# A change to a kernel

A Trainium2 kernel in raw Bass. Each change is traced through the code before it is run; then its result is given, and at the end why.

## The inputs

From the reference program:

~~~python
kernel_name = 'mk_adj_preln_d2_adj_r2_b007f1'
~~~

The reference program's inputs, by name, type and shape:

~~~text
x: float32 [64, 128, 128]
adj: float32 [128, 128]
L0_gnn_Wg0: float32 [128, 128]
L0_gnn_bg0: float32 [128]
L0_gnn_Wg1: float32 [128, 128]
L0_gnn_bg1: float32 [128]
L0_gnn_Wih: float32 [4, 512, 128]
L0_gnn_Whh: float32 [4, 512, 128]
L0_gnn_bih: float32 [4, 512]
L0_gnn_bhh: float32 [4, 512]
L1_gnn_W: float32 [3, 128, 128]
L1_gnn_bias: float32 [128]
~~~

## The kernel

This version passes the check below. Parts that the changes do not touch are left out, as marked.

~~~python
from collections import namedtuple
from contextlib import ExitStack
import concourse.bass as bass
from concourse import mybir
F32 = mybir.dt.float32
F32R = mybir.dt.float32r
ALU = mybir.AluOpType
ACT = mybir.ActivationFunctionType
B, T, D = 64, 128, 128
G = 16
GROUPS = B // G
HB = G // 2
STREAMS = 2
PACK = 512 // T
QUARTERS = 4
HBANKS = HB // PACK
EPS = 1e-5
PARTS = 3
SIDES = 2
QUADS = G // PACK
HALF = PACK // 2
END_PIECES = ((0, 2), (2, 3), (3, 4))
I, F, C, O = range(4)
FIRST_STEP = (I, C, O)
LATER_STEP = (I, C, F, O)
F_READ = LATER_STEP.index(F) + 1
SKIPS = (1, 2, 3, 4)
def lstm_units():
    units = []
    for p in SKIPS:
        chunks = max(1, (T // p) * HB // 512)
        nw = (T // p) // chunks
        for c in range(chunks):
            for j in range(p):
                for s in range(STREAMS):
                    units.append((p, s, j, c * nw, nw, FIRST_STEP if j == 0 else LATER_STEP))
    return units
UNITS = lstm_units()
GATES_BEFORE = [sum(len(u[5]) for u in UNITS[:k]) for k in range(len(UNITS) + 1)]
GATES = GATES_BEFORE[-1]
def ends_last_skip(k):
    p, s, j = UNITS[k][:3]
    return p == SKIPS[-1] and j == p - 1
STEPS_OF = [2 if u[5] == FIRST_STEP else 3 if ends_last_skip(k) else 4 for k, u in enumerate(UNITS)]
STEPS_BEFORE = [sum(STEPS_OF[:k]) for k in range(len(UNITS) + 1)]
STEPS = STEPS_BEFORE[-1]
def last_unit(k, s):
    return next((n for n in range(k - 1, -1, -1) if UNITS[n][1] == s), None)
LAST_OF = [last_unit(len(UNITS), s) for s in range(STREAMS)]
LOWS = len(UNITS) - STREAMS
WARM = 16
TURN, VALUE, SUM, FORGET = "turn", "value", "sum", "forget"
Piece = namedtuple("Piece", ["what", "n", "s", "after"])
Plan = namedtuple("Plan", [
    "at",
    "f_after",
    "quads",
    "between",
    "mid",
    "late",
])
FILL = {4: 6, 9: 6}
LOW, OWN, ADD, CENTRE, SHIFT = "low", "own", "add", "centre", "shift"
LAST = QUADS - 1
ON_SCALAR = QUADS // 2
START = {(1, 1): (Piece(TURN, 0, 1, None),), (1, 3): (Piece(SUM, -1, 0, None),),
         (2, 2): (Piece(VALUE, 0, 1, (TURN, 0)),), (3, 0): (Piece(VALUE, 1, 0, (SUM, -1)),),
         (3, 2): (Piece(VALUE, 2, 1, (VALUE, 0)),), (4, 0): (Piece(VALUE, 3, 0, (VALUE, 1)),),
         (4, 1): (Piece(TURN, 1, 1, (VALUE, 2)),), (4, 3): (Piece(SUM, 0, 0, (VALUE, 3)),),
         (5, 1): (Piece(VALUE, 4, 1, (TURN, 1)),), (6, 1): (Piece(VALUE, 5, 1, (VALUE, 4)),),
         (6, 3): (Piece(VALUE, 6, 1, (VALUE, 5)),), (7, 3): (Piece(VALUE, 7, 0, (FORGET, 6)),),
         (8, 0): (Piece(TURN, 2, 0, (VALUE, 7)),), (8, 3): (Piece(SUM, 1, 1, (FORGET, 7)),),
         (9, 3): (Piece(VALUE, 8, 0, (TURN, 2)),), (10, 3): (Piece(VALUE, 9, 1, (SUM, 1)),),
         (11, 3): (Piece(VALUE, 10, 0, (FORGET, 10)),), (12, 3): (Piece(VALUE, 11, 1, (FORGET, 11)),),
         (13, 3): (Piece(TURN, 3, 0, (FORGET, 12)),), (14, 3): (Piece(SUM, 2, 1, (FORGET, 13)),)}
START_F = {6: (SUM, 0), 7: (VALUE, 6), 10: (VALUE, 8), 11: (VALUE, 9), 12: (VALUE, 10), 13: (VALUE, 11)}
START_BETWEEN = {0: ((LOW, 0),), 1: ((ADD, -1),), 14: ((ADD, 2),)}
START_MID = {0: ((OWN, -1),), 4: ((LOW, 1),), 5: ((ADD, 0),), 7: ((OWN, 1),), 8: ((LOW, 2),),
             9: ((ADD, 1),), 12: ((OWN, 2),), 13: ((LOW, 3),)}
START_LATE = {4: ((OWN, 0),), 5: ((CENTRE, 2), (SHIFT, 0)), 6: ((SHIFT, 1), (SHIFT, 2))}
STEADY = Plan(
    at={**START, (15, 1): (Piece(VALUE, 12, 0, (TURN, 3)),), (16, 3): (Piece(VALUE, 13, 1, (SUM, 2)),),
        (17, 3): (Piece(VALUE, 14, 0, (FORGET, 16)),), (18, 3): (Piece(VALUE, 15, 1, (FORGET, 17)),)},
    f_after={**START_F, 16: (VALUE, 12), 17: (VALUE, 13), 18: (VALUE, 14), 19: (VALUE, 15)},
    quads=QUADS, between=START_BETWEEN, mid=START_MID, late={**START_LATE, 9: ((CENTRE, 3), (SHIFT, 3))})
LATE = Plan(at=START, f_after={**START_F, 16: (TURN, 3), 17: (SUM, 2)}, quads=LAST,
            between=START_BETWEEN, mid=START_MID, late={**START_LATE, 9: ((CENTRE, 3), (SHIFT, 3))})
PLANS = (None,) + (GROUPS - 2) * (STEADY,) + (LATE,)
def on_pool(g, q):
    return g == GROUPS - 1 and q < ON_SCALAR
def shifts_to(g, q):
    return QUADS * g + q + 1 - (ON_SCALAR if g == GROUPS - 1 else 0)
def present(g, n):
    return g > 0 or n >= 0
POOL_SKIPS = 3
LATE_HIGH_AT = {6: ("wi",), 7: ("wh",), 16: ("wl",)}
LATE_LOW_AT = {7: ("wi",), 9: ("wh",), 18: ("wl",)}
LATE_ORDER = ("wi", "wh", "wl")
CELL_EARLY = (1, 2, 15)
FIRST_CELL_EARLY = (1, 2, 3, 15)
IN_HALVES = (7, 13)
LN_STATS_AT = {3: range(0, 3), 5: range(3, 5), 6: range(5, 9), 10: range(9, 12), 11: range(12, G)}
LN_COMBINE_AT = 11
LN_APPLY_AT = {12: (0, 1), 16: (2, 3, 4), 17: (5, 6, 7), 18: (8, 9, 10), 19: (11, 12, 13), 20: (14, 15)}
FIRST_STATS_AT = {4: range(0, 3), 5: range(3, 6), 6: range(6, 8), 8: (8,), 9: (9,), 10: (10,), 11: range(11, 14),
                  12: range(14, G)}
FIRST_COMBINE_AT = {6: 0, 14: 1}
FIRST_APPLY_AT = {7: (0, 1), 8: (2, 3), 9: (4, 5), 10: (6, 7), 16: (8, 9), 17: (10, 11), 18: (12, 13), 19: (14, 15)}
FIRST_RELU_AT = {12: 0, 20: 1}
FIRST_U_AT = 15
LN_RELU_AT = {18: 0, 20: 1}
def program(nc, x_tbd, adj_t, adj_diag, wg0, bg0_col, wg1, bg1, wih_t, whh_t, bih_t, bhh_t, w_l1, bias, out_tbd):
    with ExitStack() as ctx:
        def sb(name, shape, dt=F32):
            return ctx.enter_context(nc.sbuf_tensor(name, shape, dt))
        def sem(name):
            return ctx.enter_context(nc.semaphore(name))
        X = sb("X", [T, B, D])
        H0 = sb("H0", [T, G, D])
        H3 = sb("H3", [T, G, D])
        HTH = sb("HTH", [128, 2, PACK * T], F32R)
        HTL = sb("HTL", [128, 2, PACK * T], F32R)
        U = sb("U", [128, STREAMS, HB * T])
        Z = sb("Z", [128, STREAMS, HB * T])
        Y = sb("Y", [T, STREAMS, HB * D])
        HH = sb("HH", [128, STREAMS, T, HB], F32R)
        HL = sb("HL", [128, STREAMS, T, HB], F32R)
        HF = sb("HF", [128, STREAMS, HB // 2, T, 2])
        SH = sb("SH", [128, STREAMS, 512], F32R)
        SL = sb("SL", [128, STREAMS, 512], F32R)
        GT = sb("GT", [128, STREAMS, 4, 512])
        CS = sb("CS", [128, STREAMS, 512])
        IC = sb("IC", [128, STREAMS, 512])
        TC = sb("TC", [128, STREAMS, 512])
        HT = sb("HT", [128, STREAMS, 512])
        WI = sb("WI", [D, 4, 4 * D])
        WH = sb("WH", [D, 3, 4 * D])
        WIH = sb("WIH", [D, 4, 4 * D], F32R)
        WIL = sb("WIL", [D, 4, 4 * D], F32R)
        WHH = sb("WHH", [D, 3, 4 * D], F32R)
        WHL = sb("WHL", [D, 3, 4 * D], F32R)
        ADJ = sb("ADJ", [T, T])
        ADJ2 = sb("ADJ2", [T, SIDES, T])
        DIAG = sb("DIAG", [T, 1])
# ... lines 145 to 147 left out
        WLH = sb("WLH", [D, PARTS, D], F32R)
        WLL = sb("WLL", [D, PARTS, D], F32R)
# ... lines 150 to 152 left out
        BIAS = sb("BIAS", [T, D])
        BI = sb("BI", [D, 16])
        BH = sb("BH", [D, 16])
        BG = sb("BG", [D, 16])
        ONES = sb("ONES", [T, D])
        IDENT = sb("IDENT", [128, 128])
# ... lines 159 to 165 left out
        LN = sb("LN", [T, 5, G])
        VE2 = sb("VE2", [T, G])
        RS2 = sb("RS2", [T, G])
        NHALF = sb("NHALF", [T, G])
        PS = ctx.enter_context(nc.psum_tensor("PS", [128, 8, 512], F32))
# ... lines 171 to 199 left out
        y_sb = sem("y_sb")
        out_ready = sem("out_ready")
        v_mm = sem("v_mm")
        h_high = sem("h_high")
        h_low = sem("h_low")
        gate_mm = sem("gate_mm")
        gate_act = sem("gate_act")
        lstm_step = sem("lstm_step")
        half_cell = sem("half_cell")
        half_tanh = sem("half_tanh")
        half_high = sem("half_high")
        half_forgot = sem("half_forgot")
        cell_ready = sem("cell_ready")
        tanh_ready = sem("tanh_ready")
        h_out = sem("h_out")
        t_mm = sem("t_mm")
        x2_ready = sem("x2_ready")
        bn2 = sem("bn2")
        var2 = sem("var2")
        rs2 = sem("rs2")
        pool_shifted = sem("pool_shifted")
        turned_up = sem("turned_up")
        centred = sem("centred")
        turn_mm = sem("turn_mm")
        turn_high = sem("turn_high")
        turn_low = sem("turn_low")
        value_mm = sem("value_mm")
        value_sb = sem("value_sb")
        own_ready = sem("own_ready")
        shifted_x = sem("shifted_x")
        out_mm = sem("out_mm")
        stored = sem("stored")
        COMBINE = 5
        def bank(s, n):
            return PS[:, 4 * s + n, :]
        def as_batches(ap):
            return ap.rearrange("p (b t) -> p b t", b=PACK)
        def windows(h, s, p, j, w0, nw):
            first = p * w0 + j
            return h[:, s, first:first + p * (nw - 1) + 1:p, :]
        def full_windows(s, p, j, w0, nw):
            first = p * w0 + j
            return HF[:, s, :, first:first + p * (nw - 1) + 1:p, :].rearrange("p c w e -> p w c e")
        def as_pairs(ap):
            return ap.rearrange("p w (c e) -> p w c e", e=2)
        def late_parts(what):
            if what == "wi":
                return WI[:, POOL_SKIPS, :], WIH[:, POOL_SKIPS, :], WIL[:, POOL_SKIPS, :]
            if what == "wh":
                return WH[:, POOL_SKIPS - 1, :], WHH[:, POOL_SKIPS - 1, :], WHL[:, POOL_SKIPS - 1, :]
            return WL1[:, :, :], WLH[:, :, :], WLL[:, :, :]
        def values(q):
            return (WI, WH)[q % 2]
        def quad(q):
            return slice(q * PACK, (q + 1) * PACK)
        def wait_apart(eng, sem, count, met, met_count):
            count = count if isinstance(count, int) else eng.snap(count)
            eng.wait_ge(met, met_count)
            eng.wait_ge(sem, count)
        block = ctx.enter_context(nc.Block())
        @block.sync
        def _(sp):
            sp.dma_start(X[:, 0:HALF, :], x_tbd[:, 0:HALF, :]).then_inc(x_first, 16)
            for q in range(QUARTERS):
                part = slice(HALF if q == 0 else q * G // QUARTERS, (q + 1) * G // QUARTERS)
                sp.dma_start(X[:, part, :], x_tbd[:, part, :]).then_inc(x_quarter[q], 16)
                if q == 0:
                    sp.dma_start(ADJ[:, :], adj_t).then_inc(w_adj, 16)
            sp.dma_start(WG0[:, :], wg0).then_inc(w_gcn, 16)
            sp.dma_start(BG0[:, :], bg0_col).then_inc(w_gcn, 16)
            sp.dma_start(WG1[:, :], wg1).then_inc(w_gcn, 16)
            sp.dma_start(BG1[:, :], bg1.rearrange("(a n) -> a n", a=1).broadcast_to([T, D])).then_inc(w_gcn, 16)
            sp.dma_start(BI[:, :], bih_t).then_inc(w_gcn, 16)
            sp.dma_start(BH[:, :], bhh_t).then_inc(w_gcn, 16)
            sp.dma_start(WI[:, :, :], wih_t).then_inc(w_ih, 16)
            sp.dma_start(WH[:, :, :], whh_t).then_inc(w_hh, 16)
            sp.dma_start(WL1[:, :, :], w_l1).then_inc(w_late, 16)
            sp.dma_start(DIAG[:, :], adj_diag).then_inc(w_late, 16)
            sp.dma_start(BIAS[:, :], bias.rearrange("(a n) -> a n", a=1).broadcast_to([T, D])).then_inc(w_late, 16)
            for g in range(1, GROUPS):
                sp.dma_start(X[:, g * G:(g + 1) * G, :], x_tbd[:, g * G:(g + 1) * G, :]).then_inc(x_rest, 16)
            def store(i):
                for q in range(QUADS):
                    pieces = END_PIECES if i == GROUPS - 1 and q == LAST else ((0, PACK),)
                    for n, (lo, hi) in enumerate(pieces):
                        if on_pool(i, q):
                            sp.wait_ge(pool_shifted, q + 1)
                        else:
                            sp.wait_ge(shifted_x, shifts_to(i, q))
                        sp.wait_ge(out_ready, QUADS * i + q + 1 + n)
                        part = slice(i * G + q * PACK + lo, i * G + q * PACK + hi)
                        sp.dma_start(out_tbd[:, part, :], X[:, part, :]).then_inc(stored, 16)
            for i in range(GROUPS):
                store(i)
            sp.wait_ge(stored, 16 * (GROUPS * QUADS + len(END_PIECES) - 1))
        @block.gpsimd
        def _(pool):
            pool.memset(ONES[:, :], 1.0).then_inc(consts, 1)
            pool.memset(NHALF[:, :], -0.5).then_inc(consts, 1)
            pool.memset(IDENT[:, :], 0.0).then_inc(consts, 1)
            pool.wait_ge(consts, 3)
            pool.affine_select(out=IDENT[:, :], in_=IDENT[:, :], compare_op=ALU.not_equal, fill=1.0,
                               base=0, pattern=[[-1, 128]], channel_multiplier=1).then_inc(consts, 1)
            def rstd(ve, var, count, rs, done, lo, hi):
                pool.wait_ge(var, count)
                pool.tensor_tensor(rs[:, lo:hi], ve[:, lo:hi], NHALF[:, lo:hi], ALU.pow).then_inc(done, 1)
            pool.wait_ge(consts, 2)
            for q in range(QUARTERS):
                part = slice(q * G // QUARTERS, (q + 1) * G // QUARTERS)
                rstd(VE1, var1, 2 * q + 2, RS1, rs1, part.start, part.stop)
                pool.wait_ge(rs1, q + 1)
                pool.tensor_tensor(SHIFT1[:, part], MINUS1[:, part], RS1[:, part], ALU.mult).then_inc(shift1, 1)
            pool.wait_ge(consts, 4)
            pool.wait_ge(w_adj, 16)
            for k, sign in enumerate((1, -1)):
                pool.affine_select(out=ADJ2[:, k, :], in_=ADJ[:, :], compare_op=ALU.is_gt, fill=0.0,
                                   base=0, pattern=[[-sign, T]], channel_multiplier=sign).then_inc(consts, 1)
            pool.wait_ge(w_ih, 16)
            done = 0
            for p in range(POOL_SKIPS):
                pairs = [(WI[:, p, :], WIH[:, p, :], WIL[:, p, :])]
                if p:
                    pool.wait_ge(w_hh, 16)
                    pairs.append((WH[:, p - 1, :], WHH[:, p - 1, :], WHL[:, p - 1, :]))
                for w, high, low in pairs:
                    pool.tensor_copy(high, w).then_inc(split_w, 1)
                    done += 1
                    pool.wait_ge(split_w, done)
                    pool.tensor_tensor(low, w, high.bitcast(F32), ALU.subtract).then_inc(split_w, 1)
                    done += 1
            def group(i):
                if i == 0:
                    for s in range(STREAMS):
                        rstd(VE1, var1, 2 * (QUARTERS + s + 1), RS1, rs1, HB * s, HB * s + HB)
                else:
                    rstd(VE1, var1, 2 * (QUARTERS + i + 2), RS1, rs1, 0, G)
                for s in range(STREAMS):
                    if i > 0:
                        pool.wait_ge(value_sb, G * (i - 1) + HB * (s + 1))
                    rstd(VE2, var2, 2 * STREAMS * i + 2 * s + 2, RS2, rs2, HB * s, HB * s + HB)
            for i in range(GROUPS - 1):
                group(i)
            i = GROUPS - 1
            for q in range(QUADS):
                pool.wait_ge(value_sb, G * (i - 1) + PACK * (q + 1))
                rstd(VE2, var2, 2 * STREAMS * i + 2 * q + 2, RS2, rs2, PACK * q, PACK * q + PACK)
                if on_pool(i, q):
                    pool.wait_ge(w_late, 48)
                    pool.wait_ge(centred, ON_SCALAR * i + q + 1)
                    part = slice(i * G + q * PACK, i * G + (q + 1) * PACK)
                    pool.tensor_tensor(X[:, part, :], X[:, part, :],
                                       BIAS[:, :].unsqueeze(1).broadcast_to([T, PACK, D]),
                                       ALU.add).then_inc(pool_shifted, 1)
        @block.tensor
        def _(pe):
            def graph_u(s, g, batches=range(HB)):
                first = isinstance(g, int) and g == 0
                if not first:
                    pe.wait_ge(h0_ready, STREAMS * (g - 1) + s + 1)
                for n in batches:
                    if first:
                        pe.wait_ge(h0_first, HB * s + n + 1)
                    ps = bank(n // PACK, F) if g == 1 and s == 0 else bank(s, 2 + n // PACK)
                    mm = pe.matmul(as_batches(ps)[:, n % PACK, :],
                                   H0[:, s * HB + n, :], ADJ[:, :], start=True, stop=True)
                    if n % PACK == PACK - 1:
                        mm.then_inc(u_mm, 1)
            def graph_z(s, g, after_transpose):
                first = isinstance(g, int) and g == 0
                for n in range(HBANKS):
                    if first and s == 0:
                        pe.wait_ge(u_first, n + 1)
                    else:
                        pe.wait_ge(u_sb, 2 * HBANKS * g + (s - 1) * HBANKS + n + 1)
                    if after_transpose:
                        pe.wait_ge(x2_ready, 2 * HBANKS * (g - 1) + s * HBANKS + n + 1)
                    pe.matmul(bank(s, n), WG0[:, :], U[:, s, 512 * n:512 * n + 512],
                              start=True, stop=True).then_inc(z_mm, 1)
            def graph_y(s, g):
                for n in range(HB):
                    if n % PACK == 0:
                        pe.wait_ge(h1_ready, 2 * HBANKS * g + s * HBANKS + n // PACK + 1)
                    mm = pe.matmul(as_batches(bank(s, 2 + n // PACK))[:, n % PACK, :],
                                   Z[:, s, T * n:T * n + T], WG1[:, :], start=True, stop=True)
                    if n % PACK == PACK - 1:
                        mm.then_inc(y_mm, 1)
            def graph_v(s, g):
                for n in range(HB):
                    if n % PACK == 0:
                        pe.wait_ge(y_sb, 2 * HBANKS * g + s * HBANKS + n // PACK + 1)
                    mm = pe.matmul(as_batches(bank(s, n // PACK))[:, n % PACK, :],
                                   Y[:, s, D * n:D * n + D], ADJ[:, :], start=True, stop=True)
                    if n % PACK == PACK - 1:
                        mm.then_inc(v_mm, 1)
            def unit(k, i, plan):
# ... lines 395 to 409 left out
                if plan is None and k == FIRST_U_AT:
                    pe.wait_ge(gate_act, GATES * i + GATES_BEFORE[prev] + F_READ)
                    graph_u(0, i + 1)
                for m, q in enumerate(gates):
                    if plan is None and q == F and k in (FIRST_U_AT + 1, FIRST_U_AT + 2):
                        pe.wait_ge(u_sb, 2 * HBANKS * (i + 1) - HBANKS + k - FIRST_U_AT)
# ... lines 416 to 426 left out
                    dst = bank(s, q)[:, 0:n].rearrange("p (w b) -> p w b", b=HB)
                    cols = slice(q * D, q * D + D)
                    pe.matmul(dst, WIH[:, p - 1, cols], x_high, start=True, stop=False)
                    pe.matmul(dst, WIL[:, p - 1, cols], x_high, start=False, stop=False)
# ... lines 431 to 444 left out
                if j > 0:
                    pe.wait_ge(lstm_step, STEPS * i + STEPS_BEFORE[prev] + STEPS_OF[prev])
                    for q in gates:
                        if i == GROUPS - 1 and k == LAST_OF[1] and q == gates[-1]:
                            pe.wait_ge(gate_act, GATES * i + GATES_BEFORE[LAST_OF[0]] + len(LATER_STEP))
                            transpose_h(0, i, range(PACK))
                        dst = bank(s, q)[:, 0:n]
                        cols = slice(q * D, q * D + D)
                        pe.matmul(dst, WHH[:, p - 2, cols], SH[:, s, 0:n], start=False, stop=False)
                        pe.matmul(dst, WHL[:, p - 2, cols], SH[:, s, 0:n], start=False, stop=False)
# ... lines 455 to 460 left out
            def transpose_h(s, i, batches=range(HB)):
                pe.wait_ge(lstm_step, STEPS * i + STEPS_BEFORE[LAST_OF[s] + 1])
                for n in batches:
                    mm = pe.transpose(as_batches(bank(s, n // PACK))[:, n % PACK, :],
                                      HF[:, s, n // 2, :, n % 2], IDENT[:, :])
                    if n % PACK == PACK - 1:
                        mm.then_inc(t_mm, 1)
            def last_turn(g, q, ps):
                if g == GROUPS - 1:
                    pe.wait_ge(centred, ON_SCALAR * g + q + 1)
                elif q < ON_SCALAR:
                    pe.wait_ge(turned_up, ON_SCALAR * g + q + 1)
                else:
                    pe.wait_ge(centred, ON_SCALAR * g + q - ON_SCALAR + 1)
                for n in range(PACK):
                    mm = pe.transpose(as_batches(ps)[:, n, :], H3[:, q * PACK + n, :], IDENT[:, :])
                mm.then_inc(turn_mm, 1)
            def last_value(g, n, ps):
                q, b = divmod(n, PACK)
                if b == 0:
                    pe.wait_ge(turn_low, QUADS * g + q + 1)
                dst = ps[:, 0:PARTS * D]
                high, low = (h[:, q % 2, b * T:b * T + T] for h in (HTH, HTL))
                w_high, w_low = (w[:, :, :].rearrange("p k e -> p (k e)") for w in (WLH, WLL))
                pe.matmul(dst, high, w_high, start=True, stop=False)
                pe.matmul(dst, high, w_low, start=False, stop=False)
                pe.matmul(dst, low, w_high, start=False, stop=True).then_inc(value_mm, 1)
            def last_side(g, q, k, ps, lo=0, hi=PACK):
                if k == 0:
                    pe.wait_ge(value_sb, G * g + q * PACK + hi)
                mm = pe.matmul(ps[:, lo * D:hi * D], ADJ2[:, k, :], values(q)[:, 1 + k, lo * D:hi * D],
                               start=(k == 0), stop=(k == SIDES - 1))
                if k == SIDES - 1 and (hi == PACK or (g == GROUPS - 1 and q == LAST)):
                    mm.then_inc(out_mm, 1)
            def last_sum(g, q, ps, lo=0, hi=PACK):
                for k in range(SIDES):
                    last_side(g, q, k, ps, lo, hi)
            def wait_read(after, g):
                what, n = after
                if what == TURN:
                    pe.wait_ge(turn_low, QUADS * g + n + 1)
                elif what == VALUE:
                    pe.wait_ge(value_sb, G * g + n + 1)
                elif what == SUM:
                    pe.wait_ge(out_ready, QUADS * g + n + 1)
                else:
                    pe.wait_ge(gate_act, GATES * g + GATES + GATES_BEFORE[n] + F_READ)
            def last_piece(piece, g):
                what, n, s, after = piece
                if not present(g, n):
                    return
                if after and present(g, after[1]):
                    wait_read(after, g)
                if what == TURN:
                    last_turn(g, n, bank(s, F))
                elif what == VALUE:
                    last_value(g, n, bank(s, F))
                else:
                    last_sum(g, n, bank(s, F))
# ... lines 520 to 535 left out
            def units(i, plan):
                for k in range(len(UNITS)):
                    unit(k, i, plan)
# ... lines 539 to 572 left out
            def tail_turn(q):
                if q < 2:
                    pe.wait_ge(x2_ready, 2 * HBANKS * i + q + 1)
                else:
                    wait_read((TURN, q - 2), i)
                last_turn(i, q, bank(0, q % 2))
            def tail_values(q):
                for n in range(q * PACK, q * PACK + PACK):
                    if n < 3:
                        wait_read((VALUE, 13 + n), i - 1)
                    else:
                        wait_read((VALUE, n - 3), i)
                    last_value(i, n, (bank(0, 3), bank(1, 2), bank(1, 3))[n % 3])
            def tail_sum(q):
                if q < 2:
                    pe.wait_ge(x2_ready, 2 * HBANKS * i + HBANKS + q + 1)
                else:
                    wait_read((SUM, q - 2), i)
                last_sum(i, q, bank(1, q % 2), 0, HALF)
                last_sum(i, q, bank(1, q % 2), HALF, PACK)
# ... lines 593 to 612 left out
        def _(act):
            def relu_h0(s, g):
                act.wait_ge(norm1, G * (g - 1) + HB * (s + 1))
                part = H0[:, s * HB:(s + 1) * HB, :]
                act.activation(part, part, ACT.Relu).then_inc(h0_ready, 1)
            def copy_u(s, g, banks=range(HBANKS)):
                for n in banks:
                    act.wait_ge(u_mm, 2 * HBANKS * g + s * HBANKS + n + 1)
                    ps = bank(n, F) if g == 1 and s == 0 else bank(s, 2 + n)
                    act.activation(U[:, s, 512 * n:512 * n + 512], ps, ACT.Copy).then_inc(u_sb, 1)
            def relu_z(s, g):
                for n in range(HBANKS):
                    act.wait_ge(z_sb, 2 * HBANKS * g + s * HBANKS + n + 1)
                    part = Z[:, s, 512 * n:512 * n + 512]
                    act.activation(part, part, ACT.Relu).then_inc(h1_ready, 1)
            def high_h(s, g):
                for n in range(HBANKS):
                    act.wait_ge(v_mm, 2 * HBANKS * g + s * HBANKS + n + 1)
                    act.activation(HH[:, s, :, n * PACK:(n + 1) * PACK],
                                   as_batches(bank(s, n)).rearrange("p b t -> p t b"),
                                   ACT.Relu).then_inc(h_high, 1)
            def late_split_high(what):
                w, high, low = late_parts(what)
                if what == "wi":
                    act.wait_ge(w_ih, 16)
                    act.wait_ge(w_hh, 16)
                else:
                    act.wait_ge(w_late, 48)
                act.activation(high, w, ACT.Copy).then_inc(late_high, 1)
            def turn_up(g, q, ps):
                act.wait_ge(turn_mm, QUADS * g + q + 1)
                act.activation(HTH[:, q % 2, :], ps, ACT.Relu).then_inc(turn_high, 1)
            def copy_value(g, n, ps):
                q, b = divmod(n, PACK)
                if b == 0 and QUADS * g + q >= 2:
                    act.wait_ge(own_ready, QUADS * g + q - 1)
                if g == GROUPS - 1 and b == 0:
                    act.wait_ge(rs2, STREAMS * g + q + 1)
                elif n % HB == 0:
                    act.wait_ge(rs2, STREAMS * g + n // HB + 1)
                act.wait_ge(value_mm, G * g + n + 1)
                act.activation(values(q)[:, 0:PARTS, b * D:b * D + D],
                               ps[:, 0:PARTS * D].rearrange("p (k e) -> p k e", k=PARTS), ACT.Copy,
                               scale=RS2[:, n:n + 1]).then_inc(value_sb, 1)
            def centre_up(g, q):
                if q == 0:
                    act.wait_ge(var2, 2 * STREAMS * g + 1)
                for b in range(q * PACK, (q + 1) * PACK):
                    done = act.activation(H3[:, b, :], X[:, g * G + b, :], ACT.Relu, bias=MINUS2[:, b:b + 1])
                done.then_inc(turned_up, 1)
            def last_copy(piece, g):
                if piece.what == TURN:
                    turn_up(g, piece.n, bank(piece.s, F))
                elif piece.what == VALUE:
                    copy_value(g, piece.n, bank(piece.s, F))
# ... lines 668 to 680 left out
            def unit(k, i, plan):
# ... lines 682 to 692 left out
                for m, q in enumerate(gates):
# ... lines 694 to 696 left out
                    act.activation(GT[:, s, q, 0:n], bank(s, q)[:, 0:n],
                                   ACT.Tanh if q == C else ACT.Sigmoid,
                                   bias=BG[:, 4 * (p - 1) + q:4 * (p - 1) + q + 1]).then_inc(gate_act, 1)
                if plan is None and k in FIRST_RELU_AT:
                    relu_h0(FIRST_RELU_AT[k], i + 1)
# ... lines 702 to 712 left out
            def units(i, more, plan):
                for k in range(len(UNITS)):
                    unit(k, i, plan)
                    for what in LATE_HIGH_AT.get(k, ()) if plan is None else ():
                        late_split_high(what)
                    if more and plan and k in LN_RELU_AT:
                        relu_h0(LN_RELU_AT[k], i + 1)
            def next_graph(i):
                if i > 0:
                    copy_u(0, i + 1)
                copy_u(1, i + 1)
                relu_z(0, i + 1)
                relu_z(1, i + 1)
                for q in range(ON_SCALAR):
                    centre_up(i, q)
                high_h(0, i + 1)
                high_h(1, i + 1)
# ... lines 730 to 740 left out
            def tail_values(q):
                for n in range(q * PACK, q * PACK + PACK):
                    copy_value(i, n, (bank(0, 3), bank(1, 2), bank(1, 3))[n % 3])
# ... lines 744 to 747 left out
        def _(dve):
            def stats1(g, batches):
                for b in batches:
                    dve.bn_stats(ST1[:, b, :], X[:, g * G + b, :]).then_inc(bn1, 1)
            def combine(st, done, count, before, minus, ve, var, lo, hi):
                diff, total, spread, square, both = (LN[:, n, lo:hi] for n in range(5))
                dve.wait_ge(done, count)
                dve.tensor_tensor(diff, st[:, lo:hi, 1], st[:, lo:hi, 4], ALU.subtract).then_inc(ln_step, 1)
                dve.tensor_tensor(total, st[:, lo:hi, 1], st[:, lo:hi, 4], ALU.add).then_inc(ln_step, 1)
                dve.tensor_tensor(spread, st[:, lo:hi, 2], st[:, lo:hi, 5], ALU.add).then_inc(ln_step, 1)
                dve.wait_ge(ln_step, before + 1)
                dve.tensor_tensor(square, diff, diff, ALU.mult).then_inc(ln_step, 1)
# ... lines 760 to 762 left out
                dve.scalar_tensor_tensor(out=both, in0=square, scalar=D / 4, in1=spread,
                                         op0=ALU.mult, op1=ALU.add).then_inc(ln_step, 1)
                dve.wait_ge(ln_step, before + 5)
                dve.tensor_scalar(ve[:, lo:hi], both, 1 / D, EPS, ALU.mult, ALU.add).then_inc(var, 1)
            def norm_h0(g, ready, batches):
                dve.wait_ge(rs1, ready)
                for b in batches:
                    dve.tensor_scalar(H0[:, b, :], X[:, g * G + b, :], MINUS1[:, b:b + 1], RS1[:, b:b + 1],
                                      ALU.add, ALU.mult).then_inc(norm1, 1)
            def bias_z(s, g):
                for n in range(HBANKS):
                    dve.wait_ge(z_mm, 2 * HBANKS * g + s * HBANKS + n + 1)
                    dve.tensor_tensor(as_batches(Z[:, s, 512 * n:512 * n + 512]), as_batches(bank(s, n)),
                                      BG0T[:, :].unsqueeze(1).broadcast_to([128, PACK, T]),
                                      ALU.add).then_inc(z_sb, 1)
            def bias_y(s, g, banks=range(HBANKS)):
                for n in banks:
                    dve.wait_ge(y_mm, 2 * HBANKS * g + s * HBANKS + n + 1)
                    dve.tensor_tensor(as_batches(Y[:, s, 512 * n:512 * n + 512]), as_batches(bank(s, 2 + n)),
                                      BG1[:, :].unsqueeze(1).broadcast_to([128, PACK, D]),
                                      ALU.add).then_inc(y_sb, 1)
            def low_h(s, g, banks=range(HBANKS)):
                for n in banks:
                    dve.wait_ge(h_high, 2 * HBANKS * g + s * HBANKS + n + 1)
                    part = slice(n * PACK, (n + 1) * PACK)
                    dve.scalar_tensor_tensor(out=HL[:, s, :, part],
                                             in0=as_batches(bank(s, n)).rearrange("p b t -> p t b"), scalar=0.0,
                                             in1=HH[:, s, :, part].bitcast(F32),
                                             op0=ALU.max, op1=ALU.subtract).then_inc(h_low, 1)
            def unit_cell(k, i):
# ... lines 793 to 797 left out
                if j == 0:
                    dve.tensor_tensor(CS[:, s, 0:n], GT[:, s, I, 0:n], GT[:, s, C, 0:n],
                                      ALU.mult).then_inc(cell_ready, 1)
                    return
                dve.tensor_tensor(IC[:, s, 0:n], GT[:, s, I, 0:n], GT[:, s, C, 0:n],
                                  ALU.mult).then_inc(lstm_step, 1)
                if i == GROUPS - 1 and k == LAST_OF[1]:
                    add_x(0, i, range(1))
                dve.wait_ge(gate_act, done + 3)
                half = n // 2 if i == 0 and k in IN_HALVES else 0
                if half:
                    dve.tensor_tensor(CS[:, s, 0:half], GT[:, s, F, 0:half], CS[:, s, 0:half],
                                      ALU.mult).then_inc(half_forgot, 1)
                dve.tensor_tensor(CS[:, s, half:n], GT[:, s, F, half:n], CS[:, s, half:n],
                                  ALU.mult).then_inc(lstm_step, 1)
                if half:
                    dve.wait_ge(lstm_step, steps + 1)
                    dve.wait_ge(half_forgot, IN_HALVES.index(k) + 1)
                    dve.tensor_tensor(CS[:, s, 0:half], IC[:, s, 0:half], CS[:, s, 0:half],
                                      ALU.add).then_inc(half_cell, 1)
                dve.wait_ge(lstm_step, steps + 2)
                dve.tensor_tensor(CS[:, s, half:n], IC[:, s, half:n], CS[:, s, half:n],
                                  ALU.add).then_inc(cell_ready, 1)
            def hidden_parts(k):
                p, s, j, w0, nw, gates = UNITS[k]
                n = nw * HB
                if j == p - 1:
                    return (as_pairs(windows(HH, s, p, j, w0, nw)), as_pairs(windows(HL, s, p, j, w0, nw)),
                            full_windows(s, p, j, w0, nw))
                return SH[:, s, 0:n], SL[:, s, 0:n], HT[:, s, 0:n]
            def unit_hidden(k, i, direct):
                p, s, j, w0, nw, gates = UNITS[k]
                n = nw * HB
                steps = STEPS * i + STEPS_BEFORE[k] + STEPS_OF[k]
                high, low, full = hidden_parts(k)
                done = 0
                if i == 0 and k in IN_HALVES:
# ... lines 835 to 843 left out
                if direct and j == p - 1 and p != SKIPS[-1]:
                    dve.tensor_tensor(high[:, done:nw], o[:, done:nw], tc[:, done:nw], ALU.mult).then_inc(lstm_step, 1)
                    dve.tensor_tensor(full, o, tc, ALU.mult).then_inc(lstm_step, 1)
                    return
                dve.tensor_tensor(full, o, tc, ALU.mult).then_inc(lstm_step, 1)
                if ends_last_skip(k):
                    return
                dve.wait_ge(lstm_step, steps - 1)
                dve.tensor_copy(high, full).then_inc(lstm_step, 1)
            def unit_low(k, i):
                if ends_last_skip(k):
                    return
                high, low, full = hidden_parts(k)
                dve.wait_ge(lstm_step, STEPS * i + STEPS_BEFORE[k] + STEPS_OF[k])
                dve.tensor_tensor(low, full, high.bitcast(F32), ALU.subtract).then_inc(h_out, 1)
            def add_x(s, i, banks=range(HBANKS)):
                for n in banks:
                    dve.wait_ge(t_mm, 2 * HBANKS * i + s * HBANKS + n + 1)
                    part = bass.ds(i * G + s * HB + n * PACK, PACK)
                    dve.tensor_tensor(X[:, part, :], as_batches(bank(s, n)), X[:, part, :],
                                      ALU.add).then_inc(x2_ready, 1)
            def stats2(s, i, lo=0, hi=HB):
                wait_apart(dve, x2_ready, 2 * HBANKS * i + HBANKS * (s + 1), x_quarter[0], 16)
                for b in range(s * HB + lo, s * HB + hi):
                    dve.bn_stats(ST2[:, b, :], X[:, i * G + b, :]).then_inc(bn2, 1)
            def combine2(s, i):
                combine(ST2, bn2, G * i + HB * (s + 1), COMBINE * (QUARTERS + 3 * i + s + 2),
                        MINUS2, VE2, var2, s * HB, s * HB + HB)
            def combine_quad(q):
                i = GROUPS - 1
                combine(ST2, bn2, G * i + PACK * (q + 1), COMBINE * (QUARTERS + 3 * i + q + 1),
                        MINUS2, VE2, var2, q * PACK, q * PACK + PACK)
            def stats_quad(q):
                i = GROUPS - 1
                wait_apart(dve, x2_ready, 2 * HBANKS * i + q + 1, x_quarter[0], 16)
                for b in range(q * PACK, q * PACK + PACK):
                    dve.bn_stats(ST2[:, b, :], X[:, i * G + b, :]).then_inc(bn2, 1)
            def centre(g, q):
                if g == GROUPS - 1:
                    wait_apart(dve, var2, 2 * STREAMS * g + 2 * q + 2, x_quarter[0], 16)
                elif q % 2 == 0:
                    wait_apart(dve, var2, 2 * STREAMS * g + q + 2, x_quarter[0], 16)
                part = bass.ds(g * G + q * PACK, PACK)
                dve.tensor_tensor(H3[:, quad(q), :], X[:, part, :],
                                  MINUS2[:, quad(q)].unsqueeze(2).broadcast_to([T, PACK, D]),
                                  ALU.add).then_inc(centred, 1)
            def turn_down(g, q, ps):
                dve.wait_ge(turn_high, QUADS * g + q + 1)
                dve.scalar_tensor_tensor(out=HTL[:, q % 2, :], in0=ps, scalar=0.0,
                                         in1=HTH[:, q % 2, :].bitcast(F32),
                                         op0=ALU.max, op1=ALU.subtract).then_inc(turn_low, 1)
            def add_bias(g, q):
                if q < ON_SCALAR and g < GROUPS - 1:
                    dve.wait_ge(turned_up, ON_SCALAR * g + q + 1)
                part = slice(g * G + q * PACK, g * G + (q + 1) * PACK)
                dve.tensor_tensor(X[:, part, :], X[:, part, :], BIAS[:, :].unsqueeze(1).broadcast_to([T, PACK, D]),
                                  ALU.add).then_inc(shifted_x, 1)
            def add_own(g, q, lo=0, hi=PACK):
                dve.wait_ge(value_sb, G * g + q * PACK + hi)
                if on_pool(g, q):
                    dve.wait_ge(pool_shifted, q + 1)
                elif g == GROUPS - 1:
                    dve.wait_ge(shifted_x, shifts_to(g, q))
                part = bass.ds(g * G + q * PACK + lo, hi - lo)
                own = as_batches(values(q)[:, 0, :])[:, lo:hi, :]
                dve.scalar_tensor_tensor(out=X[:, part, :], in0=own, scalar=DIAG[:, 0:1],
                                         in1=X[:, part, :], op0=ALU.mult, op1=ALU.add).then_inc(own_ready, 1)
            def add_out(g, q, ps, lo=0, hi=PACK, n=0):
                if n < 2:
                    wait_apart(dve, own_ready, QUADS * g + q + 1 + n, x_quarter[0], 16)
                dve.wait_ge(out_mm, QUADS * g + q + 1 + n)
                part = slice(g * G + q * PACK + lo, g * G + q * PACK + hi)
                dve.tensor_tensor(X[:, part, :], as_batches(ps)[:, lo:hi, :], X[:, part, :],
                                  ALU.add).then_inc(out_ready, 1)
            def late_split_low(what):
                w, high, low = late_parts(what)
                dve.wait_ge(late_high, LATE_ORDER.index(what) + 1)
                dve.tensor_tensor(low, w, high.bitcast(F32), ALU.subtract).then_inc(late_low, 1)
            for q in range(QUARTERS):
                lo, hi = q * G // QUARTERS, (q + 1) * G // QUARTERS
                if q == 0:
                    dve.wait_ge(x_first, 16)
                    stats1(0, range(HALF))
                dve.wait_ge(x_quarter[q], 16)
                stats1(0, range(HALF if q == 0 else lo, hi))
                combine(ST1, bn1, hi, COMBINE * q, MINUS1, VE1, var1, lo, hi)
            dve.wait_ge(w_gcn, 6 * 16)
            dve.tensor_tensor(BG[:, :], BI[:, :], BH[:, :], ALU.add).then_inc(bias_ready, 1)
            for n in range(HBANKS):
                dve.wait_ge(u_mm, n + 1)
                dve.tensor_copy(U[:, 0, 512 * n:512 * n + 512], bank(0, 2 + n)).then_inc(u_first, 1)
            dve.wait_ge(rowsum_mm, 1)
            dve.tensor_scalar(BG0T[:, :], bank(1, 0)[:, 0:T], BG0[:, 0:1], None, ALU.mult).then_inc(bias_ready, 1)
            dve.wait_ge(bias_ready, 2)
            bias_z(0, 0)
            bias_z(1, 0)
            bias_y(0, 0)
            low_h(0, 0, range(1))
            bias_y(1, 0, range(1))
            low_h(0, 0, range(1, HBANKS))
            bias_y(1, 0, range(1, HBANKS))
            low_h(1, 0)
            dve.wait_ge(x_rest, 16 * (GROUPS - 1))
            def home(plan, what, n):
                return next(bank(p.s, F) for ps in plan.at.values() for p in ps if (p.what, p.n) == (what, n))
            def last_step(what, g, q, plan):
                if not present(g, q):
                    return
                if what == CENTRE:
                    centre(g, q)
                elif what == SHIFT:
                    add_bias(g, q)
                elif what == LOW:
                    turn_down(g, q, home(plan, TURN, q))
                elif what == OWN:
                    add_own(g, q)
                else:
                    add_out(g, q, home(plan, SUM, q))
            def units(i, more, plan):
                for k in range(len(UNITS)):
                    cell_early = CELL_EARLY if plan else FIRST_CELL_EARLY
                    if k not in cell_early:
                        unit_cell(k, i)
                    for what, q in plan.mid.get(k, ()) if plan else ():
                        last_step(what, i - 1, q, plan)
                    stats_at, apply_at = (LN_STATS_AT, LN_APPLY_AT) if plan else (FIRST_STATS_AT, FIRST_APPLY_AT)
                    if more and k in stats_at:
                        stats1(i + 1, stats_at[k])
                    if more and plan and k == LN_COMBINE_AT:
                        combine(ST1, bn1, G * i + 2 * G, COMBINE * (QUARTERS + 3 * i + 1),
                                MINUS1, VE1, var1, 0, G)
                    if more and not plan and k in FIRST_COMBINE_AT:
                        s = FIRST_COMBINE_AT[k]
                        combine(ST1, bn1, G + HB * (s + 1), COMBINE * (QUARTERS + s),
                                MINUS1, VE1, var1, HB * s, HB * s + HB)
                    if more and k in apply_at:
                        norm_h0(i + 1, QUARTERS + i + 2 if plan else QUARTERS + 1 + apply_at[k][0] // HB, apply_at[k])
                    if i == GROUPS - 1 and k == LAST_OF[1]:
                        stats_quad(0)
                    unit_hidden(k, i, plan is None)
                    for what, q in plan.between.get(k, ()) if plan else ():
                        last_step(what, i - 1, q, plan)
                    if k + 1 in cell_early:
                        unit_cell(k + 1, i)
                    unit_low(k, i)
                    for what in LATE_LOW_AT.get(k, ()) if plan is None else ():
                        late_split_low(what)
                    for what, q in plan.late.get(k, ()) if plan else ():
                        last_step(what, i - 1, q, plan)
            def next_graph(i):
# ... lines 994 to 1014 left out
            next_graph(0)
            for i in range(1, GROUPS - 1):
                units(i, True, PLANS[i])
                next_graph(i)
            i = GROUPS - 1
            units(i, False, LATE)
            for q in range(2):
# ... lines 1022 to 1025 left out
                combine_quad(q)
                centre(i, q)
            add_x(1, i, range(1))
            add_own(i - 1, LAST)
# ... lines 1030 to 1032 left out
            combine_quad(2)
            centre(i, 2)
            add_own(i, 0)
            stats_quad(3)
            turn_down(i, 2, bank(0, 0))
            combine_quad(3)
            centre(i, 3)
            add_out(i - 1, LAST, bank(0, 2))
            add_out(i, 0, bank(1, 0))
            add_own(i, 1)
            add_bias(i, 2)
            turn_down(i, 3, bank(0, 1))
            add_out(i, 1, bank(1, 1))
            add_own(i, 2)
            add_out(i, 2, bank(1, 0))
            add_bias(i, LAST)
            add_own(i, LAST, 0, HALF)
            add_own(i, LAST, HALF, PACK)
            for n, (lo, hi) in enumerate(END_PIECES):
                add_out(i, LAST, (bank(1, 1), bank(0, 2), bank(0, 0))[n], lo, hi, n)
def kernel(**inputs):
# ... lines 1054 to 1058 left out
    def gates_t(w):
        return w.transpose(2, 0, 1)
# ... lines 1061 to 1077 left out
    for name, v in laid_out.items():
        v = np.ascontiguousarray(v)
        arrays[name] = v
        args.append(nc.dram_tensor(name, v.shape, _mybir.dt.from_np(v.dtype), kind="ExternalInput").ap())
    args.append(nc.dram_tensor("out_tbd", (T, B, D), _mybir.dt.float32, kind="ExternalOutput").ap())
# ... lines 1083 to 1086 left out
~~~

## The check

Each version is built for the chip and then run in the instruction-level simulator with its race detector on. The run must end, and the outputs must be finite and agree with the reference within bounds. A version can fail by a data race, a semaphore race, a deadlock, NaN or inf, wrong values, a read of memory that it has not written, or a refusal by the build. The simulator fills memory that was never written with NaN and refuses most reads of bytes that still belong to an earlier tile.

## Change 1, to the kernel above

~~~diff
--- before.py
+++ after.py
@@ -60,7 +60,7 @@
     "late",
 ])
 FILL = {4: 6, 9: 6}
-LOW, OWN, ADD, CENTRE, SHIFT = "low", "own", "add", "centre", "shift"
+LOW, OWN, ADD, CENTRE = "low", "own", "add", "centre"
 LAST = QUADS - 1
 ON_SCALAR = QUADS // 2
 START = {(1, 1): (Piece(TURN, 0, 1, None),), (1, 3): (Piece(SUM, -1, 0, None),),
@@ -77,19 +77,19 @@
 START_BETWEEN = {0: ((LOW, 0),), 1: ((ADD, -1),), 14: ((ADD, 2),)}
 START_MID = {0: ((OWN, -1),), 4: ((LOW, 1),), 5: ((ADD, 0),), 7: ((OWN, 1),), 8: ((LOW, 2),),
              9: ((ADD, 1),), 12: ((OWN, 2),), 13: ((LOW, 3),)}
-START_LATE = {4: ((OWN, 0),), 5: ((CENTRE, 2), (SHIFT, 0)), 6: ((SHIFT, 1), (SHIFT, 2))}
+START_LATE = {4: ((OWN, 0),), 5: ((CENTRE, 2),), 9: ((CENTRE, 3),)}
 STEADY = Plan(
     at={**START, (15, 1): (Piece(VALUE, 12, 0, (TURN, 3)),), (16, 3): (Piece(VALUE, 13, 1, (SUM, 2)),),
         (17, 3): (Piece(VALUE, 14, 0, (FORGET, 16)),), (18, 3): (Piece(VALUE, 15, 1, (FORGET, 17)),)},
     f_after={**START_F, 16: (VALUE, 12), 17: (VALUE, 13), 18: (VALUE, 14), 19: (VALUE, 15)},
-    quads=QUADS, between=START_BETWEEN, mid=START_MID, late={**START_LATE, 9: ((CENTRE, 3), (SHIFT, 3))})
+    quads=QUADS, between=START_BETWEEN, mid=START_MID, late=START_LATE)
 LATE = Plan(at=START, f_after={**START_F, 16: (TURN, 3), 17: (SUM, 2)}, quads=LAST,
-            between=START_BETWEEN, mid=START_MID, late={**START_LATE, 9: ((CENTRE, 3), (SHIFT, 3))})
+            between=START_BETWEEN, mid=START_MID, late=START_LATE)
 PLANS = (None,) + (GROUPS - 2) * (STEADY,) + (LATE,)
 def on_pool(g, q):
     return g == GROUPS - 1 and q < ON_SCALAR
-def shifts_to(g, q):
-    return QUADS * g + q + 1 - (ON_SCALAR if g == GROUPS - 1 else 0)
+def shifts_to(q):
+    return q + 1 - ON_SCALAR
 def present(g, n):
     return g > 0 or n >= 0
 POOL_SKIPS = 3
@@ -218,6 +218,7 @@
         var2 = sem("var2")
         rs2 = sem("rs2")
         pool_shifted = sem("pool_shifted")
+        bias_in = [sem(f"bias_in{half}") for half in range(2)]
         turned_up = sem("turned_up")
         centred = sem("centred")
         turn_mm = sem("turn_mm")
@@ -284,8 +285,10 @@
                     for n, (lo, hi) in enumerate(pieces):
                         if on_pool(i, q):
                             sp.wait_ge(pool_shifted, q + 1)
+                        elif i < GROUPS - 1:
+                            sp.wait_ge(bias_in[q // HBANKS], 16 * (i + 1))
                         else:
-                            sp.wait_ge(shifted_x, shifts_to(i, q))
+                            sp.wait_ge(shifted_x, shifts_to(q))
                         sp.wait_ge(out_ready, QUADS * i + q + 1 + n)
                         part = slice(i * G + q * PACK + lo, i * G + q * PACK + hi)
                         sp.dma_start(out_tbd[:, part, :], X[:, part, :]).then_inc(stored, 16)
@@ -337,6 +340,11 @@
                     if i > 0:
                         pool.wait_ge(value_sb, G * (i - 1) + HB * (s + 1))
                     rstd(VE2, var2, 2 * STREAMS * i + 2 * s + 2, RS2, rs2, HB * s, HB * s + HB)
+                for half, met in enumerate((turned_up, centred)):
+                    pool.wait_ge(met, ON_SCALAR * (i + 1))
+                    part = slice(i * G + half * HB, i * G + half * HB + HB)
+                    pool.dma_start(X[:, part, :], bias.rearrange("(a c n) -> a c n", a=1, c=1).broadcast_to([T, HB, D]),
+                                   accum_op=ALU.add).then_inc(bias_in[half], 16)
             for i in range(GROUPS - 1):
                 group(i)
             i = GROUPS - 1
@@ -344,8 +352,8 @@
                 pool.wait_ge(value_sb, G * (i - 1) + PACK * (q + 1))
                 rstd(VE2, var2, 2 * STREAMS * i + 2 * q + 2, RS2, rs2, PACK * q, PACK * q + PACK)
                 if on_pool(i, q):
+                    pool.wait_ge(centred, ON_SCALAR * i + q + 1)
                     pool.wait_ge(w_late, 48)
-                    pool.wait_ge(centred, ON_SCALAR * i + q + 1)
                     part = slice(i * G + q * PACK, i * G + (q + 1) * PACK)
                     pool.tensor_tensor(X[:, part, :], X[:, part, :],
                                        BIAS[:, :].unsqueeze(1).broadcast_to([T, PACK, D]),
@@ -893,8 +901,6 @@
                                          in1=HTH[:, q % 2, :].bitcast(F32),
                                          op0=ALU.max, op1=ALU.subtract).then_inc(turn_low, 1)
             def add_bias(g, q):
-                if q < ON_SCALAR and g < GROUPS - 1:
-                    dve.wait_ge(turned_up, ON_SCALAR * g + q + 1)
                 part = slice(g * G + q * PACK, g * G + (q + 1) * PACK)
                 dve.tensor_tensor(X[:, part, :], X[:, part, :], BIAS[:, :].unsqueeze(1).broadcast_to([T, PACK, D]),
                                   ALU.add).then_inc(shifted_x, 1)
@@ -902,8 +908,10 @@
                 dve.wait_ge(value_sb, G * g + q * PACK + hi)
                 if on_pool(g, q):
                     dve.wait_ge(pool_shifted, q + 1)
-                elif g == GROUPS - 1:
-                    dve.wait_ge(shifted_x, shifts_to(g, q))
+                elif g < GROUPS - 1:
+                    dve.wait_ge(bias_in[q // HBANKS], 16 * (g + 1))
+                else:
+                    dve.wait_ge(shifted_x, shifts_to(q))
                 part = bass.ds(g * G + q * PACK + lo, hi - lo)
                 own = as_batches(values(q)[:, 0, :])[:, lo:hi, :]
                 dve.scalar_tensor_tensor(out=X[:, part, :], in0=own, scalar=DIAG[:, 0:1],
@@ -951,8 +959,6 @@
                     return
                 if what == CENTRE:
                     centre(g, q)
-                elif what == SHIFT:
-                    add_bias(g, q)
                 elif what == LOW:
                     turn_down(g, q, home(plan, TURN, q))
                 elif what == OWN:
~~~

### Trace

1. The hunks, in order.
- Constants: `SHIFT` goes. `START_LATE` becomes `{4: OWN 0, 5: CENTRE 2, 9: CENTRE 3}`, and both plans share it.
- `shifts_to(q)` returns `q + 1 - ON_SCALAR`.
- New semaphores `bias_in[0]` and `bias_in[1]`.
- `store`: for groups 0 to 2 the wait becomes `bias_in[q // HBANKS] >= 16 * (i + 1)`.
- Pool `group(i)`: two accumulating DMAs add bias into X, eight batches each, after `turned_up` and after `centred`.
- Pool tail: two waits swap places.
- `add_bias`: the `turned_up` wait goes.
- `add_own`: for `g < GROUPS - 1` a wait on `bias_in[q // HBANKS] >= 16 * (g + 1)`. The last group waits on `shifted_x`.
- `last_step`: the SHIFT branch goes.

2. Constants: G=16, GROUPS=4, HB=8, PACK=4, QUADS=4, HBANKS=2, ON_SCALAR=2, LAST=3.

3. Shift counts. Earlier, `shifted_x` counted 12 shifts for groups 0 to 2, then quads 2 and 3 of group 3 at 13 and 14. Now only `add_bias(i, 2)` and `add_bias(i, LAST)` in the tail increment it. `shifts_to(2)=1` and `shifts_to(3)=2`, which agree with those two increments.

4. Is the DMA operand legal? It is issued on `pool`, and the Trainium skill's DMA page ties accumulate during DMA to SWDGE, which is the GpSimd queue. The source is DRAM `bias`, 128 floats as [1,1,128], broadcast to [128,8,128]. The destination is X[:, part, :] with the same shape, and its partitions come from dim 0. Each destination element is named once. A source may repeat. Nothing here is refused by those rules.

5. Does half 0 of the DMA collide with readers or writers of X? For group 0, `pool.wait_ge(turned_up, 2)` is met by the last activation of `centre_up(0, 1)`. ACT is strict FIFO, so batches 0 to 7 have been read. `centre_up` follows `var2`, which comes after the statistics on those batches. `add_own` then waits for the full 16 of `bias_in[0]`, and the store waits on it too. The DMA page warns that another write landing inside an accumulate is lost. Here `add_own` and `add_out` follow the complete count, since `add_out` waits `own_ready`.

6. Does half 1 collide? The pool waits `centred >= 2*(i+1)`. In `units(i+1)` on the vector queue, `centre(i, 2)` runs at k=5 and `centre(i, 3)` at k=9, each incrementing once. The second increment covers both X reads of batches 8 to 15.

7. Does the new pool waiting block trip 1? In `group(0)` the RS1 and RS2 work comes first, then `turned_up >= 2` from `next_graph(0)` on ACT. `next_graph` is partly left out on the vector side, but the ACT lines with `centre_up` are printed. The DMA for half 0 issues, and the pool then waits `centred >= 2`. In `units(1)` the vector engine at k=4 late runs `add_own(0, 0)`, waiting `bias_in[0] >= 16`, which is met. At k=5 `centre(0, 2)` needs `var2 >= 4` and takes centred to 1. At k=9 `centre(0, 3)` takes it to 2. The second DMA issues and `bias_in[1]` reaches 16. At k=7 mid, `add_own(0, 1)` needs only half 0. At k=12 mid, `add_own(0, 2)` needs `bias_in[1] >= 16`, reached after k=9. The next `rstd` on VE1 needs `var1 >= 14`, from the combine at k=11, and `norm_h0` at k=12 waits for it. There is no cycle in trip 1.

8. Which call handles quad 3 of a non-last group? `START_MID` has `0: ((OWN, -1),)`, so the quad is named as -1 of the following group. In `units(1)`, `last_step(OWN, 0, -1)` meets `present(0, -1)`, which is false, and returns. In `units(2)` the call is `last_step(OWN, 1, -1)`. `present(1, -1)` is true, so `add_own(1, -1)` is issued.

9. By hand for `add_own(1, -1)`: `value_sb >= 16*1 - 4 + 4 = 16`, the values of group 0. The X part starts at 16 - 4 = 12, which is quad 3 of group 0. `values(-1)` is WH, the same as `values(3)`. So -1 is handled correctly by all the linear formulas. Is it handled by the new one?

10. The new line is `dve.wait_ge(bias_in[q // HBANKS], 16 * (g + 1))`. `-1 // 2` is -1, and `bias_in[-1]` is `bias_in[1]`, the right semaphore. The count is 16 * (1 + 1) = 32, while the bytes belong to group 0, whose DMA brings only 16. The wait therefore asks for the DMA of group 1's upper half.

11. Can 32 arrive? The second increment of `bias_in[1]` comes from pool `group(1)`, after `pool.wait_ge(centred, 4)`. Before `units(2)`, centred is 2 from group 0. Might a left-out line of `next_graph(1)` centre more? The printed plan places `centre(1, 2)` and `centre(1, 3)` in `units(2)` at k=5 and k=9 late. The tensor side expects exactly `ON_SCALAR * g + q - ON_SCALAR + 1`, which is 3 and 4 for group 1, matching those two.

12. `add_own(1, -1)` sits at k=0 mid of `units(2)`, ahead of k=5 on the same in-order vector queue. The vector engine waits for `bias_in[1] >= 32`. The pool DMA that supplies it waits for centred 4, and centred 3 and 4 come only from vector instructions behind that wait. This is a cycle on every schedule. The direct call `add_own(i - 1, LAST)` in the tail uses g=2, q=3 and asks 48, which would be right. The call at k=0 of `units(3)` would ask 48 where 32 is due, but it is never reached.

13. Remaining places. `store` uses q from 0 to 3 with the true group, so its counts 16, 32, 48 are right. The pool tail's swapped waits both precede the same read and write of X. The removed `turned_up` wait in `add_bias` had the condition `q < ON_SCALAR and g < GROUPS - 1`, and only quads 2 and 3 of group 3 now call it.

14. Weighing: no race or refusal turned up in the first trip. The cycle at k=0 of `units(2)` does not depend on timing and comes first. The forecast is a hang, with the vector engine stuck at `bias_in[1] >= 32` and the pool stuck at `centred >= 4`.

Verdict before the run: it deadlocks (chance of passing: 3 in 100).

### Result

The version deadlocked.

~~~text
DeadlockException: Deadlock detected!
simulate(): machine quiescent with 14 timeline(s) still parked — deadlock:
  Core 0: DVE waits for PL, PL waits for DVE.
  Core 0: DVE is stuck at I-5103 (TensorScalarPtr, kernel.py:917): bias_in1 (Sem154) is 16 and must be >= 32. PL I-198 (DMACopy, kernel.py:346) would add 16, but PL is stuck at it; 1 more instruction would add to it.
  Core 0: PL is stuck at I-198 (DMACopy, kernel.py:346): centred (Sem156) is 2 and must be >= 4. DVE I-5172 (TensorTensor, kernel.py:895) would add 1, but comes 38 instructions after I-5103, where DVE i
~~~

## Trying a fix

Steps 10 and 12 found this fault: `add_own(1, -1)` asks DVE for `bias_in1` 32 while it is 16, and PL's next DMA needs `centred` 4 while it is 2. The count must follow the group that owns quad `q`. The cut message names no other wait.

~~~diff
--- before.py
+++ after.py
@@ -910,5 +910,5 @@
                     dve.wait_ge(pool_shifted, q + 1)
                 elif g < GROUPS - 1:
-                    dve.wait_ge(bias_in[q // HBANKS], 16 * (g + 1))
+                    dve.wait_ge(bias_in[q // HBANKS], 16 * (g + q // QUADS + 1))
                 else:
                     dve.wait_ge(shifted_x, shifts_to(q))
~~~

`-1 // QUADS` is -1, so the calls at k=0 of `units(2)` and `units(3)` ask 16 and 32, which the earlier groups' DMAs supply; quads 0 to 3 keep their counts. Each later `bias_in` DMA still follows a vector wait for the preceding one, so no semaphore race is expected. The remaining risk is a fault in the later groups or the tail that the hang hid; their printed waits close, so a pass is likely. Chance of passing: 90 in 100.

The patched version passed the check.

The pass confirms that, with the count taken from the quad's own group, the waits close through the later groups and the tail, and no race is reported; the patched version was not run on a chip. That each later half-0 DMA follows a vector wait for the preceding one can be read off printed lines: on the pool queue it comes after the preceding group's `centred` wait, and that count is reached by the `centre` at k=9, behind `add_own` of quad 0 at k=4 on the vector queue. It cures the fault. Both accumulating DMAs stay, each wait asks only for the DMA over its own bytes, and nothing is given up. `store` passes q from 0 to 3 and needs no such change.

## Why change 1 failed

A count built from a group index must use the group that owns the bytes. The plan entry `0: ((OWN, -1),)` names the last quad of the group before `g`, so `16 * (g + 1)` asks for one DMA too many, and that DMA needs `centre` calls behind the wait on the same queue.

Before the change no such wait existed for `g < GROUPS - 1`; the shifts ran on the vector engine, in one queue with `add_own`: ahead of it for quads 1 to 3, and after it for quad 0, whose `OWN` is at k=4 and whose `SHIFT` was at k=5.

A chip would hang too (not run): the code makes the waits circular, and the Trainium skill's page on debugging hangs lists an unsatisfiable set of semaphore waits as a cause.

The trace in hindsight. The forecast was right. Steps 9 and 10 decided it, by following q = -1 through the formulas; step 12 placed the wait ahead of the two `centre` calls. Step 11's doubt, whether left-out lines of `next_graph` could raise `centred`, is settled by the value in the message. Step 12's 48 for `units(3)` is arithmetic from the code and was not reached in the failing version. The patched version keeps both accumulating DMAs and passes, which agrees in the simulator with steps 4 to 7.

To carry over. When a new wait's count is built from a group and quad index, evaluate it for every call, including plan entries such as q = -1 that name the previous group, and check which engine must still run to supply the count.
